# A change to a kernel

A Trainium2 kernel in Tile for eight cores. Each change is traced through the code before it is run; then its result is given, and at the end why.

## The inputs

From the reference program:

~~~python
kernel_name = 'mk_xattn_ffn_d1_seqx_r4_397407'
~~~

The reference program's inputs, by name, type and shape, before any split over the cores:

~~~text
x: bfloat16 [4, 512, 256]
ctx_1024: bfloat16 [4, 512, 256]
mask_BxS2_ff1: bfloat16 [4, 512]
L0_xattn_wq: bfloat16 [256, 256]
L0_xattn_wk: bfloat16 [256, 256]
L0_xattn_wv: bfloat16 [256, 256]
L0_xattn_ln_gamma: bfloat16 [256]
L0_xattn_ln_beta: bfloat16 [256]
L0_xattn_dense_w: bfloat16 [256, 256]
L0_xattn_dense_b: bfloat16 [256]
L0_ffn_gate_w: bfloat16 [8, 256]
L0_ffn_w1: bfloat16 [8, 1024, 256]
L0_ffn_w2: bfloat16 [8, 256, 1024]
~~~

## The kernel

This version passes the check below. Lines that stand in the diff are not repeated here, as marked.

~~~python
import numpy as np
import ml_dtypes
from concourse import mybir, bass
AF = mybir.ActivationFunctionType
OP = mybir.AluOpType
BF = mybir.dt.bfloat16
F32 = mybir.dt.float32
ALL = [list(range(8))]
AX = mybir.AxisListType
CAP = 96
NU = CAP // 16
def input_shard_spec():
    b = ("core_a", "core_b")
    e = ("core_a", "core_b", "hbm")
    return {
        "ctx_1024": (b, "hbm", None),
        "mask_BxS2_ff1": (b, "hbm"),
        "L0_ffn_w1": (e, None, None),
        "L0_ffn_w2": (e, None, None),
    }
def _consts():
    p = np.arange(128)
    blk = (p[:, None] // 16 == p[None, :] // 16).astype(np.float32)
    tri = (p[:, None] < p[None, :]).astype(np.float32)
    iota8 = np.broadcast_to(np.arange(8)[None, :], (128, 8))
    blkq = ((p[:, None] % 32) // 16 == np.arange(32)[None, :] // 16).astype(np.float32)
    iota_ce = np.broadcast_to(np.repeat(np.arange(1, CAP + 1), 8)[None, :], (128, 8 * CAP))
    a, g, m = p // 32, (p // 4) % 8, p % 4
    perm = np.zeros((128, 128))
    perm[p, (m // 2) * 64 + (m % 2) * 32 + g * 4 + a] = 1
    return np.concatenate([blkq, iota8, blk, tri, perm, iota_ce], axis=1).astype(ml_dtypes.bfloat16)
NC1 = 32 + 8 + 3 * 128
def kernel(tc, ins, outs):
    nc = tc.nc
    V, S, G, T, SP = nc.vector, nc.scalar, nc.gpsimd, nc.tensor, nc.sync
    x, ctx, msk = ins["x"], ins["ctx_1024"], ins["mask_BxS2_ff1"]
    wq, wk, wv = ins["L0_xattn_wq"], ins["L0_xattn_wk"], ins["L0_xattn_wv"]
    gam, bet = ins["L0_xattn_ln_gamma"], ins["L0_xattn_ln_beta"]
    dw, db = ins["L0_xattn_dense_w"], ins["L0_xattn_dense_b"]
    gw, w1, w2 = ins["L0_ffn_gate_w"], ins["L0_ffn_w1"], ins["L0_ffn_w2"]
    out = outs[0]
    cd = nc.inline_tensor(_consts(), name="ktable")
    S.preload_act_table_set("natural_log_exp_and_others")
    def rsqrt(out_ap, in_ap, eps, scale=1.0):
        S.activation(out=out_ap, in_=in_ap, func=AF.Ln, scale=scale, bias=eps)
        S.activation(out=out_ap, in_=out_ap, func=AF.Exp, scale=-0.5)
    with (
        tc.sbuf_pool(name="sb", bufs=1) as sb,
        tc.tile_pool(name="wk2", bufs=2) as wp,
        tc.psum_pool(name="ps", bufs=1) as ps,
        tc.manual_schedule(),
    ):
        def tp():
            return ps.tile([128, 1024], BF, name="tp", tag="tp", bufs=2)
        def mm():
            return ps.tile([128, 512], F32, name="mm", tag="mm", bufs=4)
        def sm():
            return ps.tile([128, 512], F32, name="sm", tag="sm", bufs=1)
        cst = sb.tile([128, NC1 + 8 * CAP], BF, name="cst")
        ones = sb.tile([128, 128], BF, name="ones")
        ident_t = sb.tile([128, 128], BF, name="ident")
        pa = sb.tile([128, 128], BF, name="pa")
        pb = sb.tile([128, 128], BF, name="pb")
        warm = sb.tile([128, 512], BF, name="warm")
        ctx_s = sb.tile([128, 2, 256], BF, name="ctx_s")
        x_s = sb.tile([128, 2, 256], BF, name="x_s")
        x_r = sb.tile([128, 2, 256], BF, name="x_r")
        wk_s = sb.tile([128, 2, 256], BF, name="wk_s")
        wv_s = sb.tile([128, 2, 256], BF, name="wv_s")
        wq_s = sb.tile([128, 2, 256], BF, name="wq_s")
        dw_s = sb.tile([128, 2, 256], BF, name="dw_s")
        w1_s = sb.tile([128, 8, 256], BF, name="w1_s")
        w2_s = sb.tile([128, 2, 1024], BF, name="w2_s")
        gw_s = sb.tile([8, 256], BF, name="gw_s")
        msk_s = sb.tile([128, 2], BF, name="msk_s")
        gb = sb.tile([128, 2, 256], BF, name="gb")
# ... lines 77 to 86 stand in the diff
        S.dma_start(out=wv_s[:], in_=wv[:, :].rearrange("(k p) n -> p k n", p=128))
        xv = x[:, :, :].rearrange("(s r) t d -> r t s d", r=2)
        for r in range(2):
            SP.dma_start(out=x_s[r * 64:(r + 1) * 64, :, :], in_=xv[r, bass.ds(pid * 64, 64), :, :])
        SP.dma_start(out=wq_s[:], in_=wq[:, :].rearrange("(k p) n -> p k n", p=128))
        SP.dma_start(out=dw_s[:], in_=dw[:, :].rearrange("(k p) n -> p k n", p=128))
        SP.dma_start(out=gw_s[:], in_=gw[:, :])
        SP.dma_start(out=db_s[:], in_=db[:].unsqueeze(0))
        xrv = x[:, :, :].flatten_outer_dims().rearrange("(g c t m) d -> m g c t d", c=8, t=2, m=2)
        for m in range(2):
            SP.dma_start(out=x_r[m * 64:(m + 1) * 64, :, :], in_=xrv[m, :, pid, :, :])
        SP.dma_start(out=w1_s[:], in_=w1[0, :, :].rearrange("(t p) d -> p t d", p=128))
        SP.dma_start(out=w2_s[:], in_=w2[0, :, :].rearrange("(t p) f -> p t f", p=128))
# ... lines 100 to 110 stand in the diff
        blkq = cst[:, 0:32]
        iota8 = cst[:, 32:40]
        blk = cst[:, 40:168]
        tri = cst[:, 168:296]
        perm = cst[:, 296:424]
        iota_ce = cst[:, NC1:NC1 + 8 * CAP]
        keep_warm(5)
        ctxT = sb.tile([128, 2, 256], BF, name="ctxT")
        for k in range(2):
            p = tp()
# ... lines 121 to 191 stand in the diff
                T.matmul(kvp[:, i * 130:(i + 1) * 130], lhsT=kp[:, j, i * 128:(i + 1) * 128], rhs=vv[:, j, i, :], start=(j == 0 and i == 0), stop=(j == 1), skip_group_check=True)
        kvv = kvp[:, 0:260].rearrange("p (i n) -> p i n", i=2)
        kvt = sb.tile([128, 2, 32], F32, name="kvt")
        kvb = sb.tile([128, 2, 34], BF, name="kvb")
        ks2 = sb.tile([128, 2], F32, name="ks2")
        S.copy(out=ks2[:], in_=kvv[:, :, 129])
        S.copy(out=kvb[:, :, 32:34], in_=kvv[:, :, 128:130])
        for q in range(4):
            r = slice(q * 32, (q + 1) * 32)
            V.tensor_tensor(out=kvt[r, :, :], in0=kvv[r, :, q * 32:(q + 1) * 32], in1=gq[r, 0, :, :], op=OP.mult)
        for i in range(2):
            V.scalar_tensor_tensor(out=kvb[:, i, 0:32], in0=gq[:, 1, i, :], scalar=ks2[:, i:i + 1], in1=kvt[:, i, :], op0=OP.mult, op1=OP.add)
        ekv = sb.tile([128, 8, 68], BF, name="ekv")
        with tc.collective(replica_groups=ALL, shared_outs=[ekv[:]], sems=1) as cc:
            cc.remote_dma_broadcast_einops(ekv[:], kvb[:].rearrange("p i n -> p (i n)"), remote_sem=cc.sems[0], repeat="R p f -> S p R f")
            cc.wait_inc(cc.sems[0], 16, acquire=[ekv[:]])
        gps = sm()
        for g in range(2):
            for i in range(2):
                T.matmul(gps[:, g * 2 + i:g * 2 + i + 1], lhsT=gb[0:1, g, i * 128:(i + 1) * 128], rhs=ones[0:1, 0:1], start=True, stop=True)
        gpf = sb.tile([128, 2, 2], F32, name="gpf")
        stq = sb.tile([128, 2, 6], F32, name="stq")
        mvq = sb.tile([128, 2, 2], F32, name="mvq")
# ... lines 215 to 340 stand in the diff
        rs3 = sb.tile([128, 2], F32, name="rs3")
        st3 = sb.tile([128, 2, 6], F32, name="st3")
        mv3 = sb.tile([128, 2, 2], F32, name="mv3")
# ... lines 344 to 349 stand in the diff
        lg = sb.tile([128, 2, 8], F32, name="lg")
        ix = sb.tile([128, 2, 8], mybir.dt.uint32, name="ix")
        ixf = sb.tile([128, 2, 2], F32, name="ixf")
# ... lines 353 to 370 stand in the diff
        T.matmul(pp[:, 8:16], lhsT=tri, rhs=mask[:, 1, :], start=False, stop=True)
        V.scalar_tensor_tensor(out=pm[:].rearrange("p t e -> p (t e)"), in0=pp[:, 0:16], scalar=1.0, in1=mask[:].rearrange("p t e -> p (t e)"), op0=OP.add, op1=OP.mult)
        sel = sb.tile([128, 2, 8 * CAP], BF, name="sel")
        for c0, c1 in ((0, 64), (64, CAP)):
            for t in range(2):
                V.tensor_tensor(
                    out=sel[:, t, c0 * 8:c1 * 8].rearrange("p (c e) -> p c e", e=8), in0=iota_ce[:, c0 * 8:c1 * 8].rearrange("p (c e) -> p c e", e=8),
                    in1=pm[:, t, :].unsqueeze(1).broadcast_to([128, c1 - c0, 8]), op=OP.is_equal)
        xsA = sb.tile([128, 8, 2, 64], BF, name="xsA")
        xsB = sb.tile([128, 8, 2, 32], BF, name="xsB")
        xrA = sb.tile([128, 8, 2, 64], BF, name="xrA")
        xrB = sb.tile([128, 8, 2, 32], BF, name="xrB")
        with tc.collective(replica_groups=ALL, shared_outs=[xrA[:], xrB[:]], sems=2) as cc:
            for n, (xs, xr, c0, c1) in enumerate(((xsA, xrA, 0, 64), (xsB, xrB, 64, CAP))):
                w = (c1 - c0) * 8
                for k in range(2):
                    p = mm()
                    for t in range(2):
                        T.matmul(p[:, 0:w], lhsT=xn3[:, t, k * 128:(k + 1) * 128], rhs=sel[:, t, c0 * 8:c1 * 8], start=(t == 0), stop=(t == 1))
                    (V.tensor_copy if k else S.copy)(out=xs[:, :, k, :], in_=p[:, 0:w].rearrange("p (c e) -> p e c", e=8))
                cc.remote_dma_broadcast_einops(
# ... lines 392 to 412 stand in the diff
        og = sb.tile([128, 2, 2, 8], BF, name="og")
        gte = sb.tile([128, 2, 8], BF, name="gte")
        V.tensor_tensor(out=dl[:], in0=mx[:, :, 1], in1=mx[:, :, 0], op=OP.subtract)
        for t in range(2):
            S.activation(out=ee[:, t:t + 1], in_=dl[:, t:t + 1], func=AF.Exp, scale=rs3[:, t:t + 1])
        V.tensor_scalar(out=g1[:, :, 0], in0=ee[:], scalar1=1.0, scalar2=None, op0=OP.add)
        V.reciprocal(out=g1[:, :, 0], in_=g1[:, :, 0])
        V.tensor_tensor(out=g1[:, :, 1], in0=ee[:], in1=g1[:, :, 0], op=OP.mult)
        V.tensor_tensor(
            out=og[:].rearrange("p t s e -> p (t s) e"), in0=oh[:].rearrange("p t s e -> p (t s) e"),
            in1=g1[:].rearrange("p t s -> p (t s)").unsqueeze(2).broadcast_to([128, 4, 8]), op=OP.mult)
        V.tensor_tensor(out=gte[:], in0=og[:, :, 0, :], in1=og[:, :, 1, :], op=OP.add)
        cT = sb.tile([128, 2, NU, 128], BF, name="cT")
        def combine_matrix():
            for t in range(2):
                sw = wp.tile([128, 8 * CAP], BF, name="sw")
                V.tensor_tensor(
                    out=sw[:].rearrange("p (c e) -> p c e", e=8), in0=sel[:, t, :].rearrange("p (c e) -> p c e", e=8),
                    in1=gte[:, t, :].unsqueeze(1).broadcast_to([128, CAP, 8]), op=OP.mult)
                p = tp()
                for u in range(NU):
                    T.transpose(p[:, u * 128:(u + 1) * 128], sw[:, u * 128:(u + 1) * 128], ident)
                S.copy(out=cT[:, t, :, :].rearrange("p u n -> p (u n)"), in_=p[:, 0:NU * 128])
        ys = sb.tile([128, NU, 256], BF, name="ys")
        yr = sb.tile([128, NU, 256], BF, name="yr")
        every = [sb.tile([128, 8, 256], BF, name=f"every{t}") for t in range(2)]
        fin = sb.tile([128, 2, 256], BF, name="fin")
        with tc.collective(replica_groups=ALL, shared_outs=[yr[:], every[0][:], every[1][:]], sems=6) as cc:
            def ret(n, u0, u1):
                cc.remote_dma_broadcast_einops(
                    yr[:, u0:u1, :].rearrange("p u d -> p (u d)"), ys[:, u0:u1, :].rearrange("p u d -> p (u d)"),
                    remote_sem=cc.sems[n], rearrange="R (S c) f -> S (c R) f", sizes={"c": 16})
                cc.wait_inc(cc.sems[n], 16, acquire=[yr[:, u0:u1, :]])
            n = 0
            for xr, u0, u1 in ((xrA, 0, 4), (xrB, 4, NU)):
                nu = u1 - u0
                hT = sb.tile([128, 8, nu, 128], BF, name=f"hT{u0}")
                if u0:
                    combine_matrix()
                for t in range(8):
                    p = mm()
                    for k in range(2):
                        T.matmul(
                            p[:, 0:nu * 128].rearrange("p (u r c) -> p u r c", r=8, c=16), lhsT=w1T[:, k, t * 128:(t + 1) * 128],
                            rhs=xr[:, :, k, :].rearrange("p r (u c) -> p u r c", c=16), start=(k == 0), stop=(k == 1))
                    dst = hT[:, t, :, :].rearrange("p u c -> p (u c)")
                    if t % 2 == 0:
                        S.activation(out=dst, in_=p[:, 0:nu * 128], func=AF.Relu)
                    else:
                        V.tensor_scalar(out=dst, in0=p[:, 0:nu * 128], scalar1=0.0, scalar2=None, op0=OP.max)
                for v in range(nu // 2):
                    p = mm()
                    for s in range(2):
                        for t in range(8):
                            T.matmul(p[:, s * 256:(s + 1) * 256], lhsT=hT[:, t, 2 * v + s, :], rhs=w2T[:, t, :], start=(t == 0), stop=(t == 7))
                        (V.tensor_copy if s else S.copy)(out=ys[:, u0 + 2 * v + s, :], in_=p[:, s * 256:(s + 1) * 256])
                    ret(n, u0 + 2 * v, u0 + 2 * v + 2)
                    n += 1
            ov = out[:, :, :].flatten_outer_dims().rearrange("(g c t m) d -> t m g c d", c=8, t=2, m=2)
            for t in range(2):
                p = mm()
                for u in range(NU):
                    T.matmul(p[:, 0:256], lhsT=cT[:, t, u, :], rhs=yr[:, u, :], start=(u == 0), stop=(u == NU - 1))
                V.tensor_tensor(out=fin[:, t, :], in0=p[:, 0:256], in1=x2[:, t, :], op=OP.add)
                cc.remote_dma_broadcast_einops(every[t][:], fin[:, t, :], remote_sem=cc.sems[n], repeat="R p f -> S p R f")
                cc.wait_inc(cc.sems[n], 16, acquire=[every[t][:]])
                n += 1
                for m in range(2):
                    (SP, S)[m].dma_start(out=ov[t, m], in_=every[t][m * 64:(m + 1) * 64, :, :])
~~~

## The check

Each version is built for the chip and then run in the instruction-level simulator with its race detector on. The run must end, and the outputs must be finite and agree with the reference within bounds. A version can fail by a data race, a semaphore race, a deadlock, NaN or inf, wrong values, a read of memory that it has not written, or a refusal by the build. The simulator fills memory that was never written with NaN and refuses most reads of bytes that still belong to an earlier tile. Tile gives a tile its slot at its first write; tiles of one tag take their slots in the order in which the code first writes them, while other ready work may be reordered; a deadlock over slots is found when the kernel is built.

## Change 1, to the kernel above

~~~diff
--- before.py
+++ after.py
@@ -77,10 +77,10 @@
         db_s = sb.tile([1, 256], BF, name="db_s")
         KVx = sb.tile([128, 4, 2, 128], BF, name="KVx")
         ident = ident_t[:]
-        wps = ps.tile([128, 512], F32, name="wps")
         def keep_warm(n):
+            p = ps.tile([128, 512], F32, name="wt", tag="wt", bufs=1)
             for _ in range(n):
-                T.matmul(wps[:], lhsT=warm[:, 0:128], rhs=warm[:], start=True, stop=True)
+                T.matmul(p[:], lhsT=warm[:, 0:128], rhs=warm[:], start=True, stop=True)
         pid = SP.partition_id()
         S.dma_start(out=ctx_s[:], in_=ctx[0, :, :].rearrange("(p j) d -> p j d", j=2))
         S.dma_start(out=wk_s[:], in_=wk[:, :].rearrange("(k p) n -> p k n", p=128))
@@ -100,11 +100,11 @@
         V.memset(ones[:], 1.0)
         V.memset(warm[:], 0.0)
         V.memset(pb[:], -1.0 / 256)
-        V.memset(KVx[:], 0.0)
         G.affine_select(out=ident, in_=ones[:], pattern=[[-1, 128]], compare_op=OP.is_equal, fill=0.0, base=0, channel_multiplier=1)
+        G.memset(KVx[:], 0.0)
+        G.dma_start(out=msk_s[:], in_=msk[0, :].rearrange("(p j) -> p j", j=2))
         G.dma_start(out=gb[:, 0, :], in_=gam[:].partition_broadcast(128))
         G.dma_start(out=gb[:, 1, :], in_=bet[:].partition_broadcast(128))
-        G.dma_start(out=msk_s[:], in_=msk[0, :].rearrange("(p j) -> p j", j=2))
         G.dma_start(out=cst[:, 0:NC1], in_=cd[:, 0:NC1])
         G.dma_start(out=cst[:, NC1:NC1 + 8 * CAP], in_=cd[:, NC1:NC1 + 8 * CAP])
         V.tensor_tensor(out=pa[:], in0=ident, in1=pb[:], op=OP.add)
@@ -121,71 +121,70 @@
             for j in range(2):
                 T.transpose(p[:, j * 128:(j + 1) * 128], ctx_s[:, j, k * 128:(k + 1) * 128], ident)
             (V.tensor_copy if k else S.copy)(out=ctxT[:, k, :], in_=p[:, 0:256])
+        keep_warm(1)
         em = sb.tile([128, 2], F32, name="em")
         em2 = sb.tile([128, 2], F32, name="em2")
+        kp = sb.tile([128, 2, 256], BF, name="kp")
+        vv = sb.tile([128, 2, 2, 130], BF, name="vv")
+        gq = sb.tile([128, 2, 2, 32], BF, name="gq")
+        stx = sb.tile([128, 2, 6], F32, name="stx")
+        mvx = sb.tile([128, 2, 2], F32, name="mvx")
+        epx = sb.tile([128, 2], F32, name="epx")
         G.tensor_copy(out=em[:], in_=msk_s[:])
         G.tensor_tensor(out=em2[:], in0=em[:], in1=em[:], op=OP.mult)
-        kp = sb.tile([128, 2, 256], BF, name="kp")
-        vv = sb.tile([128, 2, 2, 130], BF, name="vv")
         for j in range(2):
             G.tensor_copy(out=vv[:, j, :, 128:129], in_=em[:, j:j + 1].unsqueeze(1).broadcast_to([128, 2, 1]))
             G.tensor_copy(out=vv[:, j, :, 129:130], in_=em2[:, j:j + 1].unsqueeze(1).broadcast_to([128, 2, 1]))
-        gq = sb.tile([128, 2, 2, 32], BF, name="gq")
         for q in range(4):
             r = slice(q * 32, (q + 1) * 32)
             G.tensor_tensor(
                 out=gq[r, :, :, :].rearrange("p g i n -> p (g i) n"),
                 in0=gb[r, :, :].rearrange("p g (i n) -> p (g i) n", i=2)[:, :, q * 32:(q + 1) * 32],
                 in1=blkq[r, :].unsqueeze(1).broadcast_to([32, 4, 32]), op=OP.mult)
-        pkv = [mm(), mm()]
+        xb = sb.tile([128, 2, 256], BF, name="xb")
+        G.tensor_tensor(out=xb[:], in0=x_r[:], in1=gb[:, 1, :].unsqueeze(1).broadcast_to([128, 2, 256]), op=OP.add)
         st = sb.tile([128, 2, 2, 6], F32, name="stk")
         mv = sb.tile([128, 2, 2, 2], F32, name="mvk")
         rr = sb.tile([128, 2, 2], F32, name="rrk")
         nm = sb.tile([128, 2, 2], F32, name="nmk")
-        for j in range(2):
-            for w, ww in enumerate((wk_s, wv_s)):
-                for k in range(2):
-                    T.matmul(pkv[j][:, w * 256:(w + 1) * 256], lhsT=ctxT[:, k, j * 128:(j + 1) * 128], rhs=ww[:, k, :], start=(k == 0), stop=(k == 1))
-                V.bn_stats(out=st[:, j, w, :], in_=pkv[j][:, w * 256:(w + 1) * 256])
-            for w in range(2):
-                V.bn_aggr(out=mv[:, j, w, :], in_=st[:, j, w, :])
-            if j == 0:
-                rsqrt(rr[:, 0, :], mv[:, 0, :, 1], 1e-6)
+        kts = [sb.tile([128, 256], BF, name=f"kt{j}") for j in range(2)]
+        def project(w, j):
+            p = mm()
+            for k in range(2):
+                T.matmul(p[:, 0:256], lhsT=ctxT[:, k, j * 128:(j + 1) * 128], rhs=(wk_s, wv_s)[w][:, k, :], start=(k == 0), stop=(k == 1))
+            V.bn_stats(out=st[:, w, j, :], in_=p[:, 0:256])
+            V.bn_aggr(out=mv[:, w, j, :], in_=st[:, w, j, :])
+            return p
+        pk = [project(0, j) for j in range(2)]
+        rsqrt(rr[:, 0, :], mv[:, 0, :, 1], 1e-6)
         xT = sb.tile([128, 2, 256], BF, name="xT")
-        p = tp()
+        px = tp()
         for k in range(2):
             for s_ in range(2):
-                T.transpose(p[:, (k * 2 + s_) * 128:(k * 2 + s_ + 1) * 128], x_s[:, s_, k * 128:(k + 1) * 128], ident)
-        S.copy(out=xT[:].rearrange("p k t -> p (k t)"), in_=p[:, 0:512])
-        wqp = mm()
+                T.transpose(px[:, (k * 2 + s_) * 128:(k * 2 + s_ + 1) * 128], x_s[:, s_, k * 128:(k + 1) * 128], ident)
+        pv = [project(1, j) for j in range(2)]
+        V.scalar_tensor_tensor(out=nm[:, 0, :], in0=mv[:, 0, :, 0], scalar=-1.0, in1=rr[:, 0, :], op0=OP.mult, op1=OP.mult)
+        S.activation(out=kts[0][:], in_=pk[0][:, 0:256], func=AF.Identity, scale=rr[:, 0, 0:1], bias=nm[:, 0, 0:1])
+        rsqrt(rr[:, 1, :], mv[:, 1, :, 1], 1e-6)
+        V.tensor_scalar(out=kts[1][:], in0=pk[1][:, 0:256], scalar1=rr[:, 0, 1:2], scalar2=nm[:, 0, 1:2], op0=OP.mult, op1=OP.add)
+        V.tensor_tensor(out=rr[:, 1, :], in0=rr[:, 1, :], in1=em2[:], op=OP.mult)
+        V.tensor_tensor(out=kts[0][:], in0=kts[0][:], in1=gb[:, 0, :], op=OP.mult)
+        V.scalar_tensor_tensor(out=nm[:, 1, :], in0=mv[:, 1, :, 0], scalar=-1.0, in1=rr[:, 1, :], op0=OP.mult, op1=OP.mult)
+        V.tensor_tensor(out=kts[1][:], in0=kts[1][:], in1=gb[:, 0, :], op=OP.mult)
+        for j in range(2):
+            V.tensor_tensor(out=kts[j][:], in0=kts[j][:], in1=gb[:, 1, :], op=OP.add)
+        for j in range(2):
+            V.tensor_scalar(out=kp[:, j, :], in0=kts[j][:], scalar1=0.0, scalar2=1e-6, op0=OP.max, op1=OP.add)
+        for j in range(2):
+            S.activation(out=vv[:, j, :, 0:128], in_=pv[j][:, 0:256].rearrange("p (i n) -> p i n", i=2), func=AF.Identity, scale=rr[:, 1, j:j + 1], bias=nm[:, 1, j:j + 1])
+        wqp = ps.tile([128, 512], F32, name="wqp", tag="tp", bufs=2)
         for i in range(2):
             for k in range(2):
                 T.matmul(wqp[:, i * 256:(i + 1) * 256], lhsT=(pa if i == k else pb)[:], rhs=wq_s[:, k, :], start=(k == 0), stop=(k == 1))
         wq_c = sb.tile([128, 2, 256], BF, name="wq_c")
-        V.tensor_tensor(out=rr[:, 0, 1:2], in0=rr[:, 0, 1:2], in1=em2[:, 0:1], op=OP.mult)
-        V.scalar_tensor_tensor(out=nm[:, 0, :], in0=mv[:, 0, :, 0], scalar=-1.0, in1=rr[:, 0, :], op0=OP.mult, op1=OP.mult)
-        rsqrt(rr[:, 1, :], mv[:, 1, :, 1], 1e-6)
-        kts = [wp.tile([128, 256], BF, name="kt") for _ in range(2)]
-        S.activation(out=kts[0][:], in_=pkv[0][:, 0:256], func=AF.Identity, scale=rr[:, 0, 0:1], bias=nm[:, 0, 0:1])
-        V.tensor_tensor(out=rr[:, 1, 1:2], in0=rr[:, 1, 1:2], in1=em2[:, 1:2], op=OP.mult)
-        V.scalar_tensor_tensor(out=nm[:, 1, :], in0=mv[:, 1, :, 0], scalar=-1.0, in1=rr[:, 1, :], op0=OP.mult, op1=OP.mult)
-        V.tensor_scalar(out=kts[1][:], in0=pkv[1][:, 0:256], scalar1=rr[:, 1, 0:1], scalar2=nm[:, 1, 0:1], op0=OP.mult, op1=OP.add)
-        for g, o in ((0, OP.mult), (1, OP.add)):
-            for j in range(2):
-                V.tensor_tensor(out=kts[j][:], in0=kts[j][:], in1=gb[:, g, :], op=o)
-        for j in range(2):
-            V.tensor_scalar(out=kp[:, j, :], in0=kts[j][:], scalar1=0.0, scalar2=1e-6, op0=OP.max, op1=OP.add)
-        for j in range(2):
-            S.activation(out=vv[:, j, :, 0:128], in_=pkv[j][:, 256:512].rearrange("p (i n) -> p i n", i=2), func=AF.Identity, scale=rr[:, j, 1:2], bias=nm[:, j, 1:2])
-        S.copy(out=wq_c[:].rearrange("p k t -> p (k t)"), in_=wqp[:])
-        stx = sb.tile([128, 2, 6], F32, name="stx")
-        mvx = sb.tile([128, 2, 2], F32, name="mvx")
-        epx = sb.tile([128, 2], F32, name="epx")
-        for s_ in range(2):
-            V.bn_stats(out=stx[:, s_, :], in_=x_s[:, s_, :])
-        for s_ in range(2):
-            V.bn_aggr(out=mvx[:, s_, :], in_=stx[:, s_, :])
-        V.tensor_scalar(out=epx[:], in0=mvx[:, :, 1], scalar1=1e-5, scalar2=1e-6, op0=OP.add, op1=OP.mult)
+        S.copy(out=xT[:].rearrange("p k t -> p (k t)"), in_=px[:, 0:512])
+        V.tensor_copy(out=wq_c[:].rearrange("p k t -> p (k t)"), in_=wqp[:])
+        keep_warm(2)
         kvp = mm()
         for j in range(2):
             for i in range(2):
@@ -215,126 +214,143 @@
         rsq = sb.tile([128, 2], F32, name="rsq")
         nmq = sb.tile([128, 2], F32, name="nmq")
         qn = sb.tile([128, 2, 256], BF, name="qn")
-        qp = mm()
+        rd = sb.tile([128, 2], F32, name="rd")
+        dwc = sb.tile([128, 2, 512], BF, name="dwc")
+        dbc = sb.tile([1, 512], BF, name="dbc")
+        gc = sb.tile([8, 256], BF, name="gc")
+        rg = sb.tile([8, 1], F32, name="rg")
+        rb = sb.tile([1, 1], F32, name="rb")
+        gT = sb.tile([128, 2, 8], BF, name="gT")
+        junk8 = sb.tile([8, 256], BF, name="junk8")
+        qps = [mm(), mm()]
         for s_ in range(2):
             for k in range(2):
-                T.matmul(qp[:, s_ * 256:(s_ + 1) * 256], lhsT=xT[:, k, s_ * 128:(s_ + 1) * 128], rhs=wq_c[:, k, :], start=(k == 0), stop=(k == 1))
-            V.bn_stats(out=stq[:, s_, :], in_=qp[:, s_ * 256:(s_ + 1) * 256])
+                T.matmul(qps[s_][:, 0:256], lhsT=xT[:, k, s_ * 128:(s_ + 1) * 128], rhs=wq_c[:, k, :], start=(k == 0), stop=(k == 1))
+        for s_ in range(2):
+            V.bn_stats(out=stx[:, s_, :], in_=x_s[:, s_, :])
+        for s_ in range(2):
+            V.bn_aggr(out=mvx[:, s_, :], in_=stx[:, s_, :])
+        V.tensor_scalar(out=epx[:], in0=mvx[:, :, 1], scalar1=1e-5, scalar2=1e-6, op0=OP.add, op1=OP.mult)
+        for s_ in range(2):
+            V.bn_stats(out=stq[:, s_, :], in_=qps[s_][:, 0:256])
             V.bn_aggr(out=mvq[:, s_, :], in_=stq[:, s_, :])
+        for k in range(2):
+            junk = wp.tile([128, 256], BF, name="junk")
+            S.activation(out=junk[:], in_=dw_s[:, k, :], func=AF.Copy, scale=1.0 / 256, accum_out=rd[:, k:k + 1])
+        S.copy(out=gpf[:, 0, :], in_=gps[:, 0:2])
+        S.activation(out=gpf[:, 1, :], in_=gps[:, 2:4], func=AF.Copy, bias=1e-6)
         keep_warm(4)
         for s_ in range(2):
             S.activation(out=rsq[:, s_:s_ + 1], in_=mvq[:, s_, 1:2], func=AF.Ln, bias=epx[:, s_:s_ + 1])
         S.activation(out=rsq[:], in_=rsq[:], func=AF.Exp, scale=-0.5)
+        for k in range(2):
+            V.tensor_scalar(out=dwc[:, k, 0:256], in0=dw_s[:, k, :], scalar1=rd[:, k:k + 1], scalar2=None, op0=OP.subtract)
         V.scalar_tensor_tensor(out=nmq[:], in0=mvq[:, :, 0], scalar=-1.0, in1=rsq[:], op0=OP.mult, op1=OP.mult)
-        S.activation(out=qn[:, 0, :], in_=qp[:, 0:256], func=AF.Identity, scale=rsq[:, 0:1], bias=nmq[:, 0:1])
-        V.tensor_scalar(out=qn[:, 1, :], in0=qp[:, 256:512], scalar1=rsq[:, 1:2], scalar2=nmq[:, 1:2], op0=OP.mult, op1=OP.add)
+        S.activation(out=qn[:, 0, :], in_=qps[0][:, 0:256], func=AF.Identity, scale=rsq[:, 0:1], bias=nmq[:, 0:1])
+        V.tensor_scalar(out=qn[:, 1, :], in0=qps[1][:, 0:256], scalar1=rsq[:, 1:2], scalar2=nmq[:, 1:2], op0=OP.mult, op1=OP.add)
+        G.tensor_tensor(out=dwc[:, :, 256:512], in0=dwc[:, :, 0:256], in1=gb[:, 0, :].unsqueeze(1).broadcast_to([128, 2, 256]), op=OP.mult)
         pq = tp()
         for s_ in range(2):
             for i in range(2):
                 T.transpose(pq[:, (i * 2 + s_) * 128:(i * 2 + s_ + 1) * 128], qn[:, s_, i * 128:(i + 1) * 128], ident)
-        S.copy(out=gpf[:, 0, :], in_=gps[:, 0:2])
-        S.activation(out=gpf[:, 1, :], in_=gps[:, 2:4], func=AF.Copy, bias=1e-6)
         zq = sb.tile([128, 16, 4, 2, 4], BF, name="zq")
         q1 = sb.tile([128, 16, 4, 2, 4], BF, name="q1")
         for i in range(2):
             S.activation(
                 out=zq[:].rearrange("p a b h m -> p h b m a")[:, i, :, :, :], in_=pq[:, i * 256:(i + 1) * 256].rearrange("p (b m a) -> p b m a", b=4, m=4),
                 func=AF.Identity, scale=gpf[:, 0, i:i + 1], bias=gpf[:, 1, i:i + 1])
-        V.tensor_scalar(out=q1[:], in0=zq[:], scalar1=1e-6, scalar2=None, op0=OP.max)
-        rd = sb.tile([128, 2], F32, name="rd")
-        dwc = sb.tile([128, 2, 512], BF, name="dwc")
-        dbc = sb.tile([1, 512], BF, name="dbc")
-        gc = sb.tile([8, 256], BF, name="gc")
-        rg = sb.tile([8, 1], F32, name="rg")
-        rb = sb.tile([1, 1], F32, name="rb")
-        xb = sb.tile([128, 2, 256], BF, name="xb")
-        gT = sb.tile([128, 2, 8], BF, name="gT")
-        def prep_act():
-            for k in range(2):
-                junk = wp.tile([128, 256], BF, name="junk")
-                S.activation(out=junk[:], in_=dw_s[:, k, :], func=AF.Copy, scale=1.0 / 256, accum_out=rd[:, k:k + 1])
-            junk8 = sb.tile([8, 256], BF, name="junk8")
-            S.activation(out=junk8[:], in_=gw_s[:], func=AF.Copy, scale=1.0 / 256, accum_out=rg[:])
-            S.activation(out=junk8[0:1, :], in_=db_s[:], func=AF.Copy, scale=1.0 / 256, accum_out=rb[:])
-        def prep_pool():
-            G.tensor_tensor(out=xb[:], in0=x_r[:], in1=gb[:, 1, :].unsqueeze(1).broadcast_to([128, 2, 256]), op=OP.add)
-            G.tensor_tensor(out=dbc[:, 256:512], in0=dbc[:, 0:256], in1=gb[0:1, 0, :], op=OP.mult)
-            G.tensor_tensor(
-                out=dwc[:, :, 256:512], in0=dwc[:, :, 0:256], in1=gb[:, 0, :].unsqueeze(1).broadcast_to([128, 2, 256]), op=OP.mult)
-        def prep_dve():
-            for k in range(2):
-                V.tensor_scalar(out=dwc[:, k, 0:256], in0=dw_s[:, k, :], scalar1=rd[:, k:k + 1], scalar2=None, op0=OP.subtract)
-            V.tensor_scalar(out=dbc[:, 0:256], in0=db_s[:], scalar1=rb[:], scalar2=None, op0=OP.subtract)
-            V.tensor_scalar(out=gc[:], in0=gw_s[:], scalar1=rg[:], scalar2=None, op0=OP.subtract)
-        prep_act()
-        prep_dve()
-        prep_pool()
-        p = tp()
-        for k in range(2):
-            T.transpose(p[:, k * 8:(k + 1) * 8], gc[:, k * 128:(k + 1) * 128], ident[0:8, 0:8])
-        S.copy(out=gT[:].rearrange("p k e -> p (k e)"), in_=p[:, 0:16])
+        w1T = sb.tile([128, 2, 1024], BF, name="w1T")
+        w2T = sb.tile([128, 8, 256], BF, name="w2T")
+        def w_transposes(n):
+            p = ps.tile([128, 1024], BF, name="wt", tag="wt", bufs=1)
+            for t in range(8):
+                src = w1_s[:, t, n * 128:(n + 1) * 128] if n < 2 else w2_s[:, t % 2, ((n - 2) * 4 + t // 2) * 128:((n - 2) * 4 + t // 2 + 1) * 128]
+                T.transpose(p[:, t * 128:(t + 1) * 128], src, ident)
+            return p
+        def w_evac(p, n, h, E):
+            dst = (w1T[:, n, :] if n < 2 else w2T[:, (n - 2) * 4:(n - 1) * 4, :].rearrange("p t d -> p (t d)"))[:, h * 512:(h + 1) * 512]
+            (S.copy if E is S else E.tensor_copy)(out=dst, in_=p[:, h * 512:(h + 1) * 512])
         ek = ekv[:].rearrange("p (b s) (i n) -> p b s i n", b=4, i=2)
         kss = sb.tile([128, 4, 2], F32, name="kss")
-        V.tensor_tensor(out=kss[:], in0=ek[:, :, 0, :, 32], in1=ek[:, :, 1, :, 32], op=OP.add)
         qs = sb.tile([128, 16, 32], BF, name="qs")
-        denp, nump = mm(), mm()
+        denp = [mm(), mm()]
+        nump = mm()
         den = sb.tile([128, 512], F32, name="den")
         att = sb.tile([128, 512], BF, name="att")
         attr = sb.tile([128, 2, 16, 16], BF, name="attr")
         attT = sb.tile([128, 2, 2, 128], BF, name="attT")
-        for h, E in ((0, V), (1, G)):
-            E.tensor_tensor(
+        V.tensor_tensor(out=kss[:], in0=ek[:, :, 0, :, 32], in1=ek[:, :, 1, :, 32], op=OP.add)
+        for q in range(4):
+            r = slice(q * 32, (q + 1) * 32)
+            V.tensor_tensor(out=KVx[r, :, :, q * 32:(q + 1) * 32], in0=ek[r, :, 0, :, 0:32], in1=ek[r, :, 1, :, 0:32], op=OP.add)
+        V.tensor_scalar(out=q1[:], in0=zq[:], scalar1=1e-6, scalar2=None, op0=OP.max)
+        for h in range(2):
+            V.tensor_tensor(
                 out=qs[:, h * 8:(h + 1) * 8, :].rearrange("p a (g m) -> p a g m", m=4),
                 in0=q1[:, h * 8:(h + 1) * 8].rearrange("p a b h m -> p a (b h) m"),
                 in1=kss[:].rearrange("p b h -> p (b h)").unsqueeze(1).unsqueeze(3).broadcast_to([128, 8, 8, 4]), op=OP.mult)
-            T.matmul(denp[:, h * 256:(h + 1) * 256], lhsT=blk, rhs=qs[:, h * 8:(h + 1) * 8, :].rearrange("p a g -> p (a g)"), start=True, stop=True)
-        for h in range(2):
-            hs = slice(h * 256, (h + 1) * 256)
-            S.activation(out=den[:, hs], in_=denp[:, hs], func=AF.Ln, bias=1e-6)
-        for h in range(2):
-            hs = slice(h * 256, (h + 1) * 256)
-            S.activation(out=den[:, hs], in_=den[:, hs], func=AF.Exp, scale=-1.0)
-        for q in range(4):
-            r = slice(q * 32, (q + 1) * 32)
-            V.tensor_tensor(out=KVx[r, :, :, q * 32:(q + 1) * 32], in0=ek[r, :, 0, :, 0:32], in1=ek[r, :, 1, :, 0:32], op=OP.add)
         nv = nump[:].rearrange("p (a b h m) -> p a b h m", a=16, b=4, h=2)
         for b in range(4):
             for i in range(2):
                 T.matmul(nv[:, :, b, i, :], lhsT=KVx[:, b, i, :], rhs=q1[:, :, b, i, :], start=True, stop=True)
-        pt = tp()
+        for h in range(2):
+            T.matmul(denp[h][:, 0:256], lhsT=blk, rhs=qs[:, h * 8:(h + 1) * 8, :].rearrange("p a g -> p (a g)"), start=True, stop=True)
+        S.activation(out=junk8[:], in_=gw_s[:], func=AF.Copy, scale=1.0 / 256, accum_out=rg[:])
+        S.activation(out=junk8[0:1, :], in_=db_s[:], func=AF.Copy, scale=1.0 / 256, accum_out=rb[:])
+        for h in range(2):
+            S.activation(out=den[:, h * 256:(h + 1) * 256], in_=denp[h][:, 0:256], func=AF.Ln, bias=1e-6)
+        for h in range(2):
+            S.activation(out=den[:, h * 256:(h + 1) * 256], in_=den[:, h * 256:(h + 1) * 256], func=AF.Exp, scale=-1.0)
+        wt = w_transposes(0)
+        V.tensor_scalar(out=dbc[:, 0:256], in0=db_s[:], scalar1=rb[:], scalar2=None, op0=OP.subtract)
+        V.tensor_scalar(out=gc[:], in0=gw_s[:], scalar1=rg[:], scalar2=None, op0=OP.subtract)
+        V.tensor_tensor(out=dbc[:, 256:512], in0=dbc[:, 0:256], in1=gb[0:1, 0, :], op=OP.mult)
+        w_evac(wt, 0, 0, V)
+        pt = [tp(), tp()]
         ops = [mm(), mm()]
         for t in range(2):
             T.matmul(ops[t][:], lhsT=ones[0:1, :], rhs=dbc[:], start=True, stop=False)
         for h in range(2):
-            hs = slice(h * 256, (h + 1) * 256)
-            V.tensor_tensor(out=att[:, hs], in0=nump[:, hs], in1=den[:, hs], op=OP.mult)
-            V.transpose(out=attr[:, :, h * 8:(h + 1) * 8, :].rearrange("p h a e -> p a h e"), in_=att[:, hs])
-        keep_warm(3)
-        for h in range(2):
-            hs = slice(h * 256, (h + 1) * 256)
+            V.tensor_tensor(out=att[:, h * 256:(h + 1) * 256], in0=nump[:, h * 256:(h + 1) * 256], in1=den[:, h * 256:(h + 1) * 256], op=OP.mult)
+        for h in range(2):
+            V.transpose(out=attr[:, :, h * 8:(h + 1) * 8, :].rearrange("p h a e -> p a h e"), in_=att[:, h * 256:(h + 1) * 256])
+        w_evac(wt, 0, 1, S)
+        wt = w_transposes(1)
+        w_evac(wt, 1, 0, S)
+        for h in range(2):
             for j in range(2):
-                T.transpose(pt[:, (h * 2 + j) * 128:(h * 2 + j + 1) * 128], attr[:, j, h * 8:(h + 1) * 8, :].rearrange("p a e -> p (a e)"), perm)
+                T.transpose(pt[h][:, j * 128:(j + 1) * 128], attr[:, j, h * 8:(h + 1) * 8, :].rearrange("p a e -> p (a e)"), perm)
             (V.tensor_copy if h else S.copy)(
                 out=attT[:, h, :, :].rearrange("p t (c h) -> p h (t c) ", h=2),
-                in_=pt[:, hs].rearrange("p (h c) -> p h c", h=2))
+                in_=pt[h][:, 0:256].rearrange("p (h c) -> p h c", h=2))
         x2 = sb.tile([128, 2, 256], BF, name="x2")
         x2T = sb.tile([128, 2, 256], BF, name="x2T")
         lp = sm()
         so = sb.tile([128, 2], F32, name="so")
-        p2 = tp()
+        p2 = [tp(), tp()]
         for i in range(2):
             for t in range(2):
                 T.matmul(ops[t][:], lhsT=attT[:, i, t, :], rhs=dwc[:, i, :], start=False, stop=(i == 1))
         for t in range(2):
             junk = wp.tile([128, 256], BF, name="junk")
             S.activation(out=junk[:], in_=ops[t][:, 0:256], func=AF.Square, accum_out=so[:, t:t + 1])
-            rsqrt(so[:, t:t + 1], so[:, t:t + 1], 1e-6, 1.0 / 256)
+        rsqrt(so[:], so[:], 1e-6, 1.0 / 256)
+        w_evac(wt, 1, 1, V)
+        wt = w_transposes(2)
+        w_evac(wt, 2, 0, V)
+        w_evac(wt, 2, 1, V)
+        for t in range(2):
             V.scalar_tensor_tensor(out=x2[:, t, :], in0=ops[t][:, 256:512], scalar=so[:, t:t + 1], in1=xb[:, t, :], op0=OP.mult, op1=OP.add)
-        keep_warm(4)
+        gTp = sm() if False else ps.tile([128, 1024], BF, name="gTp", tag="wt", bufs=1)
+        for k in range(2):
+            T.transpose(gTp[:, k * 8:(k + 1) * 8], gc[:, k * 128:(k + 1) * 128], ident[0:8, 0:8])
+        S.copy(out=gT[:].rearrange("p k e -> p (k e)"), in_=gTp[:, 0:16])
+        wt = w_transposes(3)
         for t in range(2):
             for k in range(2):
-                T.transpose(p2[:, (t * 2 + k) * 128:(t * 2 + k + 1) * 128], x2[:, t, k * 128:(k + 1) * 128], ident)
-            S.copy(out=x2T[:, :, t * 128:(t + 1) * 128], in_=p2[:, t * 256:(t + 1) * 256].rearrange("p (k n) -> p k n", k=2))
+                T.transpose(p2[t][:, k * 128:(k + 1) * 128], x2[:, t, k * 128:(k + 1) * 128], ident)
+            S.copy(out=x2T[:, :, t * 128:(t + 1) * 128], in_=p2[t][:, 0:256].rearrange("p (k n) -> p k n", k=2))
+        for t in range(2):
             for k in range(2):
                 T.matmul(lp[:, t * 8:(t + 1) * 8], lhsT=x2T[:, k, t * 128:(t + 1) * 128], rhs=gT[:, k, :], start=(k == 0), stop=(k == 1))
         xn3 = sb.tile([128, 2, 256], BF, name="xn3")
@@ -344,6 +360,7 @@
         nm3 = sb.tile([128, 2], F32, name="nm3")
         for t in range(2):
             V.bn_stats(out=st3[:, t, :], in_=x2[:, t, :])
+        for t in range(2):
             V.bn_aggr(out=mv3[:, t, :], in_=st3[:, t, :])
         rsqrt(rs3[:], mv3[:, :, 1], 1e-5)
         mx = sb.tile([128, 2, 8], F32, name="mx")
@@ -353,18 +370,20 @@
         oh = sb.tile([128, 2, 2, 8], BF, name="oh")
         mask = sb.tile([128, 2, 8], BF, name="mask")
         pm = sb.tile([128, 2, 8], BF, name="pm")
-        for t in range(2):
-            V.tensor_copy(out=lg[:, t, :], in_=lp[:, t * 8:(t + 1) * 8])
+        V.tensor_copy(out=lg[:].rearrange("p t e -> p (t e)"), in_=lp[:, 0:16])
+        for t in range(2):
             V.max(out=mx[:, t, :], in_=lg[:, t, :])
+        for t in range(2):
             V.max_index(out=ix[:, t, :], in_max=mx[:, t, :], in_values=lg[:, t, :])
+        V.tensor_copy(out=ixf[:], in_=ix[:, :, 0:2])
         V.scalar_tensor_tensor(out=nm3[:], in0=mv3[:, :, 0], scalar=-1.0, in1=rs3[:], op0=OP.mult, op1=OP.mult)
         for t in range(2):
             S.activation(out=xn3[:, t, :], in_=x2[:, t, :], func=AF.Identity, scale=rs3[:, t:t + 1], bias=nm3[:, t:t + 1])
-        V.tensor_copy(out=ixf[:], in_=ix[:, :, 0:2])
         V.tensor_tensor(
             out=oh[:].rearrange("p t s e -> p (t s) e"), in0=iota8.unsqueeze(1).broadcast_to([128, 4, 8]),
             in1=ixf[:].rearrange("p t s -> p (t s)").unsqueeze(2).broadcast_to([128, 4, 8]), op=OP.is_equal)
         V.tensor_tensor(out=mask[:], in0=oh[:, :, 0, :], in1=oh[:, :, 1, :], op=OP.add)
+        keep_warm(3)
         pp = sm()
         T.matmul(pp[:, 0:8], lhsT=tri, rhs=mask[:, 0, :], start=True, stop=True)
         T.matmul(pp[:, 8:16], lhsT=ones[:], rhs=mask[:, 0, :], start=True, stop=False)
@@ -392,21 +411,9 @@
                     xr[:].rearrange("p r k c -> p r (k c)"), xs[:].rearrange("p r k c -> p r (k c)"),
                     remote_sem=cc.sems[n], rearrange="R p S f -> S p R f")
                 cc.wait_inc(cc.sems[n], 16, acquire=[xr[:]])
-        w1T = sb.tile([128, 2, 1024], BF, name="w1T")
-        for k in range(2):
-            p = tp()
-            for t in range(8):
-                T.transpose(p[:, t * 128:(t + 1) * 128], w1_s[:, t, k * 128:(k + 1) * 128], ident)
-            S.copy(out=w1T[:, k, 0:512], in_=p[:, 0:512])
-            V.tensor_copy(out=w1T[:, k, 512:1024], in_=p[:, 512:1024])
-        w2T = sb.tile([128, 8, 256], BF, name="w2T")
-        for h in range(2):
-            p = tp()
-            for t in range(4):
-                for k in range(2):
-                    T.transpose(p[:, (t * 2 + k) * 128:(t * 2 + k + 1) * 128], w2_s[:, k, (h * 4 + t) * 128:(h * 4 + t + 1) * 128], ident)
-            S.copy(out=w2T[:, h * 4:h * 4 + 2, :].rearrange("p t d -> p (t d)"), in_=p[:, 0:512])
-            V.tensor_copy(out=w2T[:, h * 4 + 2:h * 4 + 4, :].rearrange("p t d -> p (t d)"), in_=p[:, 512:1024])
+        w_evac(wt, 3, 0, S)
+        w_evac(wt, 3, 1, V)
+        keep_warm(4)
         dl = sb.tile([128, 2], F32, name="dl")
         ee = sb.tile([128, 2], F32, name="ee")
         g1 = sb.tile([128, 2, 2], F32, name="g1")
~~~

### Trace

1. Hunks in order.
 - `wps` is dropped; `keep_warm` now takes a tile of tag "wt", one buffer.
 - The `KVx` memset moves to GpSimd and the mask DMA moves earlier.
 - K and V projections get one `mm` tile each; `st`, `mv`, `rr`, `nm` become indexed `[w, j]`; `wqp` moves to tag "tp"; `xb` and the x statistics move.
 - `qps`, `denp`, `pt`, `p2` become pairs; the weight transposes are spread out through "wt"; `gTp` uses "wt".
 - Routing loops are split, and `keep_warm(3)` is added before `pp`.
 - The old weight block is replaced by `w_evac(wt, 3, 0, S)`, `w_evac(wt, 3, 1, V)` and `keep_warm(4)`.

2. PSUM space. Tags tp 2, mm 4, sm 1, wt 1 give 8 banks. A [128, 1024] bf16 tile and a [128, 512] fp32 tile are both 2048 bytes per partition, so `wqp` under "tp" and warm tiles under "wt" do not enlarge a slot. The Trainium skill's page on PSUM gives 8 banks of 2 KiB per partition. It fits exactly.

3. Are the new index orders consistent? `project(w, j)` writes `st[:, w, j, :]` and `mv[:, w, j, :]`. K uses `rr[:, 0, j]`, computed from `mv[:, 0, :, 1]` after both K projections. V uses `rr[:, 1, :]`, multiplied by `em2[:]`, then `nm[:, 1, :]` is formed from the scaled value. For j=1 the old code had `rr[:, 1, 1:2]` times `em2[:, 1:2]`; the new one has `rr[:, 1, 1]` times `em2[:, 1]`. Same numbers, and `vv` reads `rr[:, 1, j:j + 1]`.

4. The "mm" rotation. First writes run pk0, pk1, pv0, pv1, then kvp, qps0, qps1, nump, denp0, denp1, ops0, ops1. kvp needs one of the first four: pk0 is read by `bn_stats` and by the `kts[0]` activation, both earlier. qps0 and qps1 follow pk1 and pv0, read by `kts[1]` and the `vv` activations. nump follows pv1. denp0 and denp1 follow kvp and qps0, all of whose reads precede them.
 ops0 can follow qps1, read by `qn[:, 1, :]`. If ops1 had to reuse nump, whose `att` reads stand later in the code, it would wait on VectorE; those reads need only nump and `den`, both fed by earlier matmuls. No cycle in either case.

5. The "tp" rotation: two ctx tiles, px, wqp, pq, pt0, pt1, p2[0], p2[1], then the combine tiles. `S.copy` of px and `V.tensor_copy` of wqp precede pq; pq's `zq` reads precede pt; the `attT` copies precede p2. Closed.

6. The "wt" rotation, one slot: warm 5, 1, 2, 4, weights 0, 1, 2, gTp, weights 3, warm 3, warm 4. Warm tiles have no reader, so each frees after its matmuls. Weights 0 is emptied by V (half 0) and S (half 1) before `w_transposes(1)`; weights 1 by S and V before `w_transposes(2)`; weights 2 by V twice before gTp; gTp by `S.copy` into `gT` before weights 3.

7. Does warm 3 wait for something that waits for it? `wt = w_transposes(3)` still holds the slot when `keep_warm(3)` is written, and `w_evac(wt, 3, 0, S)` and `w_evac(wt, 3, 1, V)` come later, after the `xs` copies. If all engines kept strict code order, PE would stall at warm 3, `pp` and the sel matmuls would stand behind it, the `xs` copies would never be fed, and ScalarE would never reach its evacuation: a cycle.
 The stated rule is looser. First writes of one tag keep code order, and other ready work may be reordered. Both evacuations depend only on `w_transposes(3)`, write untouched parts of `w2T`, and need nothing from warm 3, `pp`, `sel` or the collective. They are ready before the warm tile needs its slot, so the dependency graph with slot order added has no cycle: weights 3, its two evacuations, warm 3. Whether `tc.manual_schedule()` removes that freedom is not in the printed lines, so this remains the place of risk.

8. Do weight addresses match? For n=1, t=7, the source is `w1_s[:, 7, 128:256]` and the destination `w1T[:, 1, 896:1024]`, as before. For n=3, t=5, the source is `w2_s[:, 1, 768:896]` at column 640; the old loop with h=1, t=2, k=1 gave (2*2+1)*128 = 640 and block 6. The last, t=7, gives block 7, k=1, column 896. All eight halves are written once before the FFN reads `w1T` and `w2T`.

9. Accumulation flags. `ops[t]` starts with the `dbc` matmul and ends at `i == 1`; between them come transposes into "wt" and "tp" only. The Trainium skill's PSUM page limits what a starting matmul clears to the bank containing its output, so the open groups in ops0 and ops1 survive. `lp` groups finish one at a time; `nump` groups are single matmuls.

10. Writers before readers. `rd` is filled by the junk activations before `dwc[:, k, 0:256]`; GpSimd fills `dwc[:, :, 256:512]` from that; `rg` and `rb` precede `gc` and `dbc`; both `dbc` halves precede the ops matmuls. `gc` precedes gTp. `epx` is written before the Ln that takes it as bias. `xb` on GpSimd follows the `x_r` and `gb` loads. `KVx` is zeroed whole before VectorE writes its four diagonal blocks, and Tile orders the two engines.

11. Legality. GpSimd's moved work (`KVx`, `xb`, `dwc`) is SBUF only. PSUM reads are by ScalarE or VectorE, one PSUM input each. `so` is normalised in one rsqrt after both Square sums. `lg` takes all 16 columns of `lp`, both t groups done. Transposes into bf16 tiles have even, contiguous runs.

12. Weighing. Arithmetic, addresses, bank counts and flags agree with the earlier version. The riskiest new access is the first write of `keep_warm(3)` into the single "wt" slot while weights 3 is live; it closes on `w_evac(wt, 3, 0, S)` and `w_evac(wt, 3, 1, V)` being ready and free to run first. If engine order were held strictly, the outcome would be a slot deadlock at build. By the stated rule the forecast is a pass, with that as the main doubt.

Verdict before the run: it passes the check (chance of passing: 60 in 100).

### Result

The version deadlocked.

~~~text
concourse.bass_interp.DeadlockException: Deadlock detected!
Tile wt_491 (needed by I-492, InstMatmult from kernel.py::83) is waiting for a slot of tag 'wt' (without tag= or offset=, a tile's tag is its name) of pool 'ps' (bufs=1); all of that tag's slots are held by wt_443.
If the tiles on a line above must be live at the same time, raise bufs= for their tag or give some of them another tag.
Core 0, ins I-493, InstMatmult from kernel.py::83 deadlocked waiting for instruction I-492, InstMatmult from kernel.py::83 to start in instruction I-493
Core 0, ins I-494, InstMatmult from kernel.py::83 deadlocked waiting for instruction I-493, InstMatmult from kernel.py::83 to start in instruction I-494
Core 0, ins I-496, InstMatmult from kernel.py::388 deadlocked waiting for instruction I-494, InstMatmult from kernel.py::83 to start in instruction I-496
Core 0, ins I-497, InstMatmult from kernel.py::389 deadlocked waiting for instruction I-496, InstMatmult from kernel.py::388 to start in instruction I-497
Core 0, ins I-498, InstMatmult from kernel.py::390 deadlocked waiting for instruction I-497, InstMatmult from kernel.py::389 to start in instruction I-498
Core 0, ins I-498, InstMatmult from kernel.py::390 deadlocked waiting for instruction I-496, InstMatmult from kernel.py::388 to start in instruction I-498
Core 0, ins I-499, InstTensorScalarPtr from kernel.py::391 deadlocked waiting for instruction I-496, InstMatmult from kernel.py::388 to complete in instruction I-499
Core 0, ins I-499, InstTensorScalarPtr from kernel.py::391 deadlocked waiting for instruction I-498, InstMatmult from kernel.py::390 to complete in instruction I-499
Core 0, ins I-501, InstTensorTensor from kernel.py::395 deadlocked waiting for instruction I-499, InstTensorScalarPtr from kernel.py::391 to complete in instruction I-501
Core 0, ins I-502, InstTensorTensor from kernel.py::395 deadlocked waiting for instruction I-499, InstTensorScalarPtr from
~~~

## Trying a fix

Step 7 found it: `wt_491` is the tile of `keep_warm(3)`, and `wt_443` is `w_transposes(3)`. I-496 to I-498 (lines 388 to 390) are the `pp` matmuls, behind which both `w_evac(wt, 3, ...)` calls are trapped. They must precede the warm tile. The message is cut after I-502.

~~~diff
--- before.py
+++ after.py
@@ -384,4 +384,6 @@
             in1=ixf[:].rearrange("p t s -> p (t s)").unsqueeze(2).broadcast_to([128, 4, 8]), op=OP.is_equal)
         V.tensor_tensor(out=mask[:], in0=oh[:, :, 0, :], in1=oh[:, :, 1, :], op=OP.add)
+        w_evac(wt, 3, 0, S)
+        w_evac(wt, 3, 1, V)
         keep_warm(3)
         pp = sm()
@@ -412,6 +414,4 @@
                     remote_sem=cc.sems[n], rearrange="R p S f -> S p R f")
                 cc.wait_inc(cc.sems[n], 16, acquire=[xr[:]])
-        w_evac(wt, 3, 0, S)
-        w_evac(wt, 3, 1, V)
         keep_warm(4)
         dl = sb.tile([128, 2], F32, name="dl")
~~~

Both copies now need only the finished weight transposes and earlier ScalarE and VectorE work, so the "wt" slot frees before `keep_warm(3)`. Every earlier "wt" tile is already emptied before the next one in code order, and `keep_warm(4)` follows a tile without readers. Buffer counts and addresses stay as they were. The remaining risk is a second fault after line 391 or a wrong value that the deadlock hid; the printed later code shows none. Chance of passing: 90 in 100.

The patched version passed the check.

The run confirms that the moved evacuations remove the deadlock and that no second fault stood behind it; nothing was run on a chip. The patch cures the fault and keeps the rest of the change. It gives up having these two copies behind the exchange: they now stand before the `pm` and `sel` work on VectorE and the `xs` copies on ScalarE. Moving `keep_warm(3)` behind the late evacuations would also close the order, but would lose the warm-up before `pp`.

## Why change 1 failed

With one buffer under a tag, a tile's last read must be able to run before the next tile's first write, and `tc.manual_schedule()` did not move the late reads forward here. Before the change `keep_warm` wrote the separate tile `wps`, which never took a slot from the weight transposes; those used "tp" after the exchange, each tile copied out at once.

On a chip. The build stops while the instructions are being ordered, so no program exists and nothing reaches a chip.

The trace in hindsight. Step 7 found the right place and the exact cycle, "PE would stall at warm 3", then closed it with "The stated rule is looser" and "They are ready before the warm tile needs its slot". That assumed the scheduler would lift `w_evac(wt, 3, 0, S)` and `w_evac(wt, 3, 1, V)` over earlier work on ScalarE and VectorE. The printed `tc.manual_schedule()` pointed the other way; the step named it and left it open. The rule only says that ready work may be reordered, which is no promise that a particular reader will be.

Step 6 counted the evacuations of tiles 0, 1 and 2 of `w_transposes` before the next "wt" first write, but listed warm 3 after weights 3 without noting that none stands between them. Step 12 repeated the assumption, so the forecast of a pass rested on it. The patched version supplies the missing order in the code itself.

To carry over. When a change under `tc.manual_schedule()` makes tiles share the slots of a tag, follow each engine's written order and check that every read of the old tile can run before the first write of the tile that takes its slot. A read written later on another engine closes only if neither it nor anything ahead of it on that engine needs that write or work queued behind it; do not count on a later reader being moved forward.
